# Decoder layer: self-attention, cross-attention, gated feed-forward with 16-bit quantised activations

A Trainium2 kernel in raw Bass, and a series of changes to it. Each change is traced through the code, then its result is given.

The kernel runs self-attention, cross-attention and a gated feed-forward over 4,096 tokens, taken as eight blocks of 512 in the feed-forward. In `project_gate` the sync engine loads a block into `hb`, ScalarE and VectorE round it to quantised steps, TensorE turns it into PSUM banks 6 and 7, and ScalarE copies it to `xqT` and to a reduced-format high part `xh`, whose remainder VectorE puts in `xl`. TensorE then forms the gate product in banks 0 to 5 from three high and low pairings, and ScalarE copies each bank into `raw`. `project_up` reuses `xqT` and stores part of the up projection in the DRAM tensor `ud`, which `down` loads again. Every engine has its own program, and counting semaphores, waited on with `wait_ge` or through `hold`, order the engines.

## The inputs

The reference program's inputs, by name, type and shape:

~~~text
x: float32 [4, 1024, 256]
ctx_1024: float32 [4, 154, 256]
L0_attn_Wq: float32 [256, 256]
L0_attn_bq: float32 [256]
L0_attn_Wk: float32 [256, 256]
L0_attn_bk: float32 [256]
L0_attn_Wv: float32 [256, 256]
L0_attn_bv: float32 [256]
L0_attn_Wo: float32 [256, 256]
L0_attn_bo: float32 [256]
L0_attn_dist_emb: float32 [73, 16]
L0_xattn_Wq: float32 [256, 256]
L0_xattn_bq: float32 [256]
L0_xattn_Wk: float32 [256, 256]
L0_xattn_bk: float32 [256]
L0_xattn_Wv: float32 [256, 256]
L0_xattn_bv: float32 [256]
L0_ffn_w_gate: float32 [768, 256]
L0_ffn_w_up: float32 [768, 256]
L0_ffn_w_down: float32 [256, 768]
~~~

## The kernel

This version passes the check below. Parts that the changes do not touch are left out, as marked.

~~~python
import concourse.bass as bass
from concourse import mybir
from contextlib import ExitStack
F32 = mybir.dt.float32
F32R = mybir.dt.float32r
BF16 = mybir.dt.bfloat16
ALU = mybir.AluOpType
ACT = mybir.ActivationFunctionType
AX = mybir.AxisListType
P = 128
B, L, D = 4, 1024, 256
N = B * L
NH, HD = 16, 16
LEFT, RIGHT = 64, 8
NJ = LEFT + RIGHT
G = 4
NIT = B * NH // G
HALF = 512
TL = L // P
PADL = P
TW = PADL + NJ + P
WIN = LEFT + P + RIGHT
ZL = LEFT
STEPS = 32
KR = 6 * HD
NP_BUF = 4
LC = 154
FI = 768
FT = FI // P
NBLK = N // HALF
NSC = 5
EPS = 1e-5
QMAX = 32767.0
U16 = 65536.0
TINY = 1e-12
MAGIC = 1.5 * 2.0 ** 23
RMAX = bass.bass_isa.ReduceOp.max
NR = 4
def self_attention(nc, sem, ad, xT, wqT, wkT, wvT, bq, bk, bv, emb, part_of_row, e_lo, e_hi, ident):
    NT = 2 * NIT
    QS = 3
    NW = 3
    NPR = 3
    NB = 3
    LEAD = 8
    CH = 16
    WRAP = RIGHT
    LP = 184
    NC = LP + NJ
    TWID = NC + P
    WID = 2 * P
    VW = HD + 1
    NEG = -3.0e38
    BLKS = 2 * B
    ROW_AT = {0: 0, 1: 1, 3: 2, 4: 3}
    OUT_AT, SHIFT_AT = 2, 5
    ctx = ExitStack()
    with ctx:
        def sb(name, shape, dt=F32):
            return ctx.enter_context(nc.sbuf_tensor(name, shape, dt))
        def dram(name, shape, dt=F32):
            return nc.dram_tensor(name, shape, dt, kind="Internal").ap()
# ... lines 63 to 66 left out
        psT = ctx.enter_context(nc.psum_tensor("scoresT", [P, NB, HALF], F32))
        psO = ctx.enter_context(nc.psum_tensor("attn_out", [P, HALF], F32))
        psX = ctx.enter_context(nc.psum_tensor("scores_for_max", [P, 2, L], F32))
# ... lines 70 to 133 left out
        with ExitStack() as early:
            def sbe(name, shape, dt=F32):
                return early.enter_context(nc.sbuf_tensor(name, shape, dt))
# ... lines 137 to 151 left out
        NCONST = 5 + 6
        A_OUT = (14, 9)
        order = [("row", T, j) for T in range(3) for j in range(4)] + [("shift", 0, 0)]
        FIRST = len(order)
# ... lines 156 to 166 left out
        def entries_to(*what):
            return entry[what] + 1
        def bank_of(n):
            return n % 2 if n < FIRST else (n - FIRST) % NB
        def reads_before(n):
            if n < FIRST:
                return max(0, n - 1)
            return max(FIRST, n - NB + 1)
# ... lines 175 to 181 left out
        def chunks_of(T, kt):
            first = CH * (T + 1) + LEAD + 2 * kt
            return [(c // CH, c % CH) for c in (first, first + 1) if c < CH * NT]
        def a_bank(n):
            return psT[:, NB - 1, :] if n % 2 == 0 else psO[:]
        def q_slot(i):
            return i % QS
        def q_loads(i):
            return 16 * 4 * (i // QS + 1)
        @block.sync
        def _(sp):
            def load_x(k):
                if k >= 2:
                    sp.wait_ge(a_full, 6 * (k - 1))
                sp.dma_start(xs[:, k % 2], xT[:, k * HALF:(k + 1) * HALF].rearrange("(c p) n -> p c n", p=P)).then_inc(a_x[k % 2], 16)
# ... lines 197 to 206 left out
            def store_part(k, n):
# ... lines 208 to 210 left out
                for gg in range(2):
                    dst = (qd, kd)[n // 2][4 * b + 2 * (n % 2) + gg].rearrange("t r h n -> (r h) t n")
                    src = part[gg * G * HD:(gg + 1) * G * HD, hf, n]
                    sp.dma_start(dst[:, :, cols], src).then_inc(a_out[hf], 16)
                    if n >= 2 and hf == 0:
                        sp.dma_start(dst[:, :, L:L + WRAP], src[:, :, 0:WRAP]).then_inc(a_out[hf], 16)
            def store_values(k):
                b, hf = k // 2, k % 2
                cols = slice(hf * HALF, (hf + 1) * HALF)
                sp.wait_ge(a_v, 2 * k + 2)
                sp.dma_start(vd[b, cols].rearrange("(t p) c -> p t c", p=P), vs[:, hf].rearrange("p t h r -> p t (h r)")).then_inc(a_out[hf], 16)
                if hf == 0:
                    sp.dma_start(vd[b, L:L + WRAP], vs[0:WRAP, hf, 0].rearrange("p h r -> p (h r)")).then_inc(a_out[hf], 16)
            def three(t, i, p0, p1, lo, hi):
                return t[i, p0:p1].rearrange("t r h n -> (t r) h n")[:, :, lo:hi]
# ... lines 226 to 246 left out
            def load_v(i):
                src = vd[i // 4, WRAP:WRAP + L, G * VW * (i % 4):G * VW * (i % 4 + 1)]
                sp.dma_start(vS[:, i % 2], src.rearrange("(t p) c -> p t c", p=P)).then_inc(ld_v[i % 2], 16)
# ... lines 250 to 262 left out
            def place_shift(T):
                sp.wait_ge(t_read, entries_to("shift", T, 0))
                for h in range(G):
                    sp.dma_start(qT[96:102, q_slot(T // 2), h, T % 2 * HALF:(T % 2 + 1) * HALF],
                                 sh[6 * h:6 * h + 6, T % 2]).then_inc(sh_in[T % 2], 16)
            def store_attn(T):
                sp.wait_ge(an_ready, T + 1)
                dst = ad[T // 2][T % 2 * HALF:(T % 2 + 1) * HALF, :].rearrange("(t p) n -> p t n", p=P)
                sp.dma_start(dst, an[:, T % 2]).then_inc(an_out[T % 2], 16)
# ... lines 272 to 351 left out
        def _(pool):
            small = [0]
            def link(ins):
                small[0] += 1
                ins.then_inc(m_small, 1)
                pool.wait_ge(m_small, small[0])
# ... lines 358 to 360 left out
            def low(k, n):
                hf = k % 2
                pool.wait_ge(a_mid, 4 * k + 1 + n)
                nc.gpsimd.tensor_tensor(part[:, hf, n, 2, :], rem[:, hf, n, :], part[:, hf, n, 1, :], ALU.subtract).then_inc(a_low, 1)
            def pad_row(T, j):
                pool.wait_ge(t_read, entries_to("row", T, j))
                nc.gpsimd.tensor_copy(rows[:, j, :, 0:LP], rows[:, j, :, LP:LP + 1].to_broadcast([P, G, LP])).then_inc(r_padded, 1)
            def cut_window(T):
                pool.wait_ge(m_top, T + 1)
                cut = win[:, T % NW, 0, :, 0:P - WRAP] if T % 2 == 0 else win[:, T % NW, 3, :, WID - WRAP:WID]
                nc.gpsimd.memset(cut, 0.0).then_inc(w_cut, 1)
# ... lines 372 to 417 left out
        def _(act):
# ... lines 419 to 425 left out
            def middle(k, n):
                hf = k % 2
                act.wait_ge(a_rem, 4 * k + 1 + n)
                nc.scalar.activation(part[:, hf, n, 1, :], rem[:, hf, n, :], ACT.Copy).then_inc(a_mid, 1)
            def take(*what):
                n = entry[what]
                act.wait_ge(t_full, n + 1)
                return psT[:, bank_of(n), :]
            def copy_row(T, j):
                bank = take("row", T, j)
                if T:
                    act.wait_ge(st_row[j], 16 * T)
                nc.scalar.activation(rows[:, j, :, LP:NC], bank[:, 0:G * NJ].rearrange("p (h n) -> p h n", h=G), ACT.Copy).then_inc(t_read, 1)
            def copy_shift(T):
                bank = take("shift", T, 0)
                if T >= 2:
                    act.wait_ge(sh_in[T % 2], 16 * G * (T // 2))
                nc.scalar.activation(sh[:, T % 2, :], bank[0:24], ACT.Copy).then_inc(t_read, 1)
            def copy_values(T):
                bank = take("out", T, 0)
                if T >= 2:
                    act.wait_ge(an_ready, T - 1)
                nc.scalar.activation(ov[:, T % 2, :], bank, ACT.Copy).then_inc(t_read, 1)
            def exps(T, kt, h):
                bank = take("score", T, G * kt + h)
# ... lines 451 to 454 left out
            def copy_out(T):
                act.wait_ge(pv_done, TL * (T + 1))
                nc.scalar.activation(ot[:], psO[:], ACT.Copy).then_inc(o_copied, 1)
            for k, n in steps:
                if n < 4:
# ... lines 460 to 482 left out
        def _(dve):
            small = [0]
            def link(ins):
                small[0] += 1
                ins.then_inc(s_dve, 1)
                dve.wait_ge(s_dve, small[0])
# ... lines 489 to 505 left out
            link(nc.vector.scalar_tensor_tensor(embS[:], embp[:, 2, :], prow[:, 2:3], embt[:, 0, :], ALU.mult, ALU.add))
            nc.vector.tensor_scalar(nidb[:], idf[:], -1.0, None, ALU.mult).then_inc(s_prep, 1)
            dve.wait_ge(s_ones, 1)
            def remainder(k, n):
# ... lines 510 to 513 left out
                nc.vector.scalar_tensor_tensor(rem[:, hf, n, :], a_bank(n), colc[:, n:n + 1], part[:, hf, n, 0, :],
                                               ALU.add, ALU.subtract).then_inc(a_rem, 1)
            def values(k, v):
                hf = k % 2
# ... lines 518 to 600 left out
            def bank_for(*what):
                n = entry[what]
                if reads_before(n):
                    pe.wait_ge(t_read, reads_before(n))
                return psT[:, bank_of(n), :]
# ... lines 606 to 709 left out
def decoder_rest(nc, sem, ad, x, ident, woT, bo, ctxT, xwq, xwkT, xwvT, xbq, xbk, xbv, w_up, w_gate, w_down, out):
    h2d = nc.dram_tensor("second_norm", [NBLK, HALF, D], F32, kind="Internal").ap()
    ud = nc.dram_tensor("up_raw", [NBLK, P, FT * HALF], F32, kind="Internal").ap()
    s_held = sem("f_held")
    def hold(eng, s, value):
        eng.wait_ge(s, value)
        eng.sem_inc(s_held, 1)
    def tokens(t, n):
        return t[bass.ds(n, 1)].rearrange("a (q p) d -> p (a q) d", p=P)
    with ExitStack() as ctx:
        def sb(name, shape, dt=F32):
            return ctx.enter_context(nc.sbuf_tensor(name, shape, dt))
# ... lines 722 to 737 left out
        ps = ctx.enter_context(nc.psum_tensor("banks", [P, 8, HALF], F32))
# ... lines 739 to 772 left out
        def norm_apply(dve, i, hf, h, to):
            hold(dve, l_rstd, i + 1)
            for q in range(4):
                last = nc.vector.tensor_scalar(to[:, q, :], h[:, q, :], mv[:, hf, q, 0:1], rstd[:, hf, q:q + 1],
                                               ALU.subtract, ALU.mult)
            return last
        def largest_of(dve, k):
            nc.vector.tensor_reduce(top[:, k:k + 1], amax[:, k, :], AX.X, ALU.max).then_inc(t_top, 1)
        def scale_of(dve, k, unit=1.0, coarse=None):
            dve.wait_ge(t_all, k + 1)
            largest = top_all[:, k:k + 1]
            if coarse is not None:
                nc.vector.tensor_tensor(largest, largest, coarse, ALU.mult).then_inc(t_coarse, 1)
                dve.wait_ge(t_coarse, 2)
            nc.vector.tensor_scalar(step[:, k:k + 1], largest, 1.0 / QMAX, TINY * unit, ALU.mult, ALU.max).then_inc(t_step, 1)
            dve.wait_ge(t_step, k + 1)
            nc.vector.reciprocal(inv[:, k:k + 1], step[:, k:k + 1]).then_inc(t_inv, 1)
            if coarse is not None:
                dve.wait_ge(t_inv, k + 1)
                nc.vector.tensor_tensor(inv[:, k:k + 1], inv[:, k:k + 1], coarse, ALU.mult).then_inc(t_inv, 1)
        def scale_pool(pool, k):
            pool.wait_ge(t_top, k + 1)
            nc.gpsimd.partition_all_reduce(top_all[:, k:k + 1], top[:, k:k + 1], P, RMAX).then_inc(t_all, 1)
        cross_attention(nc, sem, hold, tokens, ad, x, ident, woT, bo, ctxT, xwq, xwkT, xwvT, xbq, xbk, xbv,
                        w_up, w_gate, w_down, h2d, idf, wuT, wgT, wdT, neg_half, magic, s_half, amax, ps,
                        l_sum, norm_stats, norm_rstd, norm_scalar)
        with ExitStack() as feed:
            raw = feed.enter_context(nc.sbuf_tensor("raw", [P, NBLK, FT * HALF], F32))
            ub = feed.enter_context(nc.sbuf_tensor("ub", [P, 2, FT * HALF], F32))
            with ExitStack() as first:
                xqT = first.enter_context(nc.sbuf_tensor("xqT", [P, 2, NBLK, HALF], F32))
                project_gate(nc, sem, hold, tokens, h2d, idf, wgT, magic, step, inv, t_inv, ps, xqT, raw, amax, largest_of, scale_of, scale_pool)
                project_up(nc, sem, hold, wuT, ud, magic, step, inv, t_inv, ps, xqT, raw, ub, amax, largest_of, scale_of, scale_pool)
            down(nc, sem, hold, tokens, h2d, ud, wdT, magic, coarse, t_coarse, step, inv, t_inv, ps, raw, ub, amax,
                 largest_of, scale_of, scale_pool, l_sum, norm_stats, norm_rstd, norm_apply, out)
def cross_attention(nc, sem, hold, tokens, ad, x, ident, woT, bo, ctxT, xwq, xwkT, xwvT, xbq, xbk, xbv,
                    w_up, w_gate, w_down, h2d, idf, wuT, wgT, wdT, neg_half, magic, s_half, amax, ps,
                    l_sum, norm_stats, norm_rstd, norm_scalar):
    with ExitStack() as ctx:
        def sb(name, shape, dt=F32):
            return ctx.enter_context(nc.sbuf_tensor(name, shape, dt))
        wo = sb("wo", [P, 2, D])
        xq_w = sb("xq_w", [P, 2, D])
        xk_w = sb("xk_w", [P, 2, D])
        xv_w = sb("xv_w", [P, 2, D])
        bot = sb("bot", [P, D])
        bvt = sb("xbvt", [P, D])
        bqk = sb("bqk", [P, 4])
        cT = sb("cT", [P, 2, B, LC])
        kx = sb("kx", [P, 2, B, LC])
        kq = sb("kq", [P, 2, B, LC])
        kb = sb("kb", [1, B, LC])
        ones = sb("ones", [1, P])
        vx = sb("vx", [P, 2, B, D])
        at = sb("at", [P, 2, 4, D])
        xt = sb("xt", [P, 2, 4, D])
        atT = sb("atT", [P, 2, 2, HALF])
        h = sb("h", [P, 2, 4, D])
        h1 = sb("h1", [P, 2, 4, D])
        h1T = sb("h1T", [P, 2, 2, HALF])
        hr = sb("hr", [P, 2, 4, D])
        nm = sb("nm", [P, 2, 4])
# ... lines 835 to 879 left out
        NC_IN = 6
        TAIL = LC - P
        def front_norm(b, hf):
            return hf if isinstance(b, int) and b == 0 else 4 * b - 2 + hf
        def back_norm(b, hf, more):
            return 4 * b + 4 + hf if more else 4 * b + 2 + hf
        def run_steps(eng, step_of):
            step_of(0, False, True)
            step_of(1, True, True)
            with eng.Fori(2, B - 1) as b:
                step_of(b, True, True)
            step_of(B - 1, True, False)
        @block.sync
        def _(sp):
            sp.dma_start(cT[:].rearrange("p c b t -> p c (b t)"), ctxT.rearrange("(c p) n -> p c n", p=P)).then_inc(c_key, 16)
            sp.dma_start(xk_w[:], xwkT.rearrange("(c p) n -> p c n", p=P)).then_inc(c_key, 16)
            sp.dma_start(bqk[:, 0:2], xbq).then_inc(c_key, 16)
            sp.dma_start(bqk[:, 2:4], xbk).then_inc(c_key, 16)
            for to, w in ((xv_w, xwvT), (xq_w, xwq), (wo, woT)):
                sp.dma_start(to[:], w.rearrange("(c p) n -> p c n", p=P)).then_inc(c_in, 16)
            sp.dma_start(bvt[:], xbv).then_inc(c_in, 16)
            sp.dma_start(bot[:], bo).then_inc(c_in, 16)
            sp.dma_start(idf[:], ident).then_inc(c_in, 16)
            def load(b, before=True):
                for hf in range(2):
                    n = 2 * b + hf
                    if before:
                        hold(sp, d_t1, n - 1)
                        hold(sp, d_h1, n - 1)
                    for gr in range(4):
                        sp.dma_start(at[:, hf, :, gr * G * HD:(gr + 1) * G * HD],
                                     ad[bass.ds(4 * b + gr, 1), hf * HALF:(hf + 1) * HALF, :].rearrange(
                                         "a (q p) d -> p (a q) d", p=P)).then_inc(ld[hf], 16)
                    sp.dma_start(xt[:, hf], tokens(x, n)).then_inc(ld[hf], 16)
            def store(b):
                for hf in range(2):
                    hold(sp, d_h2, 2 * b + hf + 1)
                    sp.dma_start(tokens(h2d, 2 * b + hf), h2[:, hf]).then_inc(d_st[hf], 16)
            load(0, False)
            for j, w in enumerate((w_up, w_gate)):
                sp.dma_start(wn[j][:].rearrange("p (t d) -> p t d", d=D), w.rearrange("(t p) d -> p t d", p=P)).then_inc(w_in[j], 16)
            sp.dma_start(wn[2][:].rearrange("p (t d) -> p t d", d=FI), w_down.rearrange("(t p) d -> p t d", p=P)).then_inc(w_in[2], 16)
            load(1)
            with sp.Fori(2, B) as b:
                load(b)
                store(b - 2)
            store(B - 2)
            store(B - 1)
            for hf in range(2):
                sp.wait_ge(d_st[hf], 16 * B)
        @block.gpsimd
        def _(pool):
            nc.gpsimd.memset(magic[:, 0:1], MAGIC)
            nc.gpsimd.memset(magic[:, 1:2], -MAGIC)
            nc.gpsimd.memset(ones[:], 1.0)
            nc.gpsimd.memset(neg_half[:], -0.5).then_inc(s_half, 1)
            pool.wait_ge(s_half, 1)
            def front(b):
                for hf in range(2):
                    hold(pool, ld[hf], 16 * 5 * (b + 1))
                    nc.gpsimd.tensor_tensor(xt[:, hf], xt[:, hf], bot[:].unsqueeze(1).to_broadcast([P, 4, D]), ALU.add).then_inc(d_bo, 1)
                for hf in range(2):
                    norm_rstd(pool, front_norm(b, hf), hf)
            pool.wait_ge(c_in, 16 * NC_IN)
            front(0)
            with pool.Fori(0, B - 1) as b:
                front(b + 1)
                for hf in range(2):
                    norm_rstd(pool, back_norm(b, hf, True), 2 + hf)
            for hf in range(2):
                norm_rstd(pool, back_norm(B - 1, hf, False), 2 + hf)
        @block.scalar
        def _(act):
# ... lines 953 to 967 left out
            def copy_front(b, hf):
                hold(act, d_t1, 2 * b + hf + 1)
                nc.scalar.activation(atT[:, hf], ps[:, 2 * hf:2 * hf + 2, :], ACT.Copy).then_inc(d_atT, 1)
            def norm_back(b, again, more):
                for hf in range(2):
# ... lines 973 to 976 left out
            def step_of(b, before, more):
                for hf in range(2):
                    hold(act, d_t2, 2 * b + hf + 1)
                    nc.scalar.activation(h1T[:, hf], ps[:, 2 * hf:2 * hf + 2, :], ACT.Copy).then_inc(d_h1T, 1)
                for hf in range(2):
                    if before:
                        hold(act, l_sum, back_norm(b - 1, hf, True) + 1)
                    nc.scalar.activation(hr[:, hf], h1[:, hf], ACT.Copy).then_inc(d_hr, 1)
                if before:
                    norm_back(b - 1, not (isinstance(b, int) and b == 1), True)
# ... lines 987 to 995 left out
                for hf in range(2):
                    hold(act, d_t3, 2 * b + hf + 1)
                    nc.scalar.activation(eT[:, hf, 0, :], ps[:, 2 * hf, :], ACT.Copy)
                    nc.scalar.activation(eT[0:TAIL, hf, 1, :], ps[0:TAIL, 2 * hf + 1, :], ACT.Copy).then_inc(d_eT, 1)
                if more:
                    for hf in range(2):
# ... lines 1002 to 1007 left out
            for j, to in enumerate((wuT, wgT, wdT)):
                w = to[:].rearrange("p a b -> p (a b)")
                for k in range(3):
                    act.wait_ge(w_turn, 3 * j + k + 1)
                    nc.scalar.activation(w[:, k * HALF:(k + 1) * HALF], ps[:, (3 * j + k) % 4, :], ACT.Copy).then_inc(w_copy, 1)
            norm_back(B - 1, True, False)
        @block.vector
        def _(dve):
# ... lines 1016 to 1022 left out
            def dequantise(j):
# ... lines 1024 to 1033 left out
                dve.wait_ge(w_over, j + 1)
                nc.vector.tensor_scalar(wn[j][:], wn[j][:], MAGIC, MAGIC, ALU.add, ALU.subtract).then_inc(w_round, 1)
                dve.wait_ge(w_round, j + 1)
                nc.vector.tensor_tensor(v, v, ws[j][:].unsqueeze(2).to_broadcast([P, FT * D // 32, 32]),
                                        ALU.mult).then_inc(w_deq, 1)
            def largest(b):
                for hf in range(2):
                    n = 2 * b + hf
                    hold(dve, d_h2, n + 1)
                    nc.vector.tensor_reduce(amax[:, 0, bass.ds(n, 1)], h2[:, hf].rearrange("p q d -> p (q d)"), AX.X, ALU.max,
                                            apply_absolute_value=True).then_inc(d_am, 1)
# ... lines 1045 to 1178 left out
            for j in range(3):
                pe.wait_ge(w_deq, j + 1)
                for k in range(3):
                    bank = 3 * j + k
                    if bank >= 4:
                        pe.wait_ge(w_copy, bank - 3)
                    for u in range(4):
                        v = 4 * k + u
                        if j < 2:
                            c, t = v // FT, v % FT
                            src = wn[j][:, t * D + c * P:t * D + (c + 1) * P]
                        else:
                            t, c = v // 2, v % 2
                            src = wn[j][:, c * FI + t * P:c * FI + (t + 1) * P]
                        last = tr(ps[:, bank % 4, u * P:(u + 1) * P], src, idf[:])
                    last.then_inc(w_turn, 1)
def run_pairs(eng, body):
    body(0, 0, False)
    body(1, 1, False)
    with eng.Fori(1, NBLK // 2) as j:
        body(2 * j, 0, True)
        body(2 * j + 1, 1, True)
def run_kept_first(eng, body):
    body(0, NBLK - 2, 0, True)
    body(1, NBLK - 1, 1, True)
    with eng.Fori(0, NBLK // 2 - 1) as j:
        for par in range(2):
            body(2 * j + 2 + par, 2 * j + par, par)
def flat(t, n):
    return t[:, bass.ds(n, 1), :].rearrange("p a n -> p (a n)")
def project_gate(nc, sem, hold, tokens, h2d, idf, wgT, magic, step, inv, t_inv, ps, xqT, raw, amax, largest_of, scale_of, scale_pool):
    with ExitStack() as ctx:
        hb = ctx.enter_context(nc.sbuf_tensor("hb", [P, 2, 4, D], F32))
        wgh = ctx.enter_context(nc.sbuf_tensor("w_gate_high", [P, 2, FI], F32R))
        wgl = ctx.enter_context(nc.sbuf_tensor("w_gate_low", [P, 2, FI], F32R))
        xh = ctx.enter_context(nc.sbuf_tensor("x_high", [P, 2, 2, HALF], F32R))
        xl = ctx.enter_context(nc.sbuf_tensor("x_low", [P, 2, 2, HALF], F32R))
        f_ld = [sem(f"f_ld{j}") for j in range(2)]
        f_x = sem("f_x")
        f_xq = sem("f_xq")
        f_t = sem("f_t")
        f_xqT = sem("f_xqT")
        f_xl = sem("f_xl")
        f_wh = sem("f_wh")
        f_wl = sem("f_wl")
        f_g = sem("f_g")
        f_gc = sem("f_gc")
        f_ga = sem("f_ga")
        block = ctx.enter_context(nc.Block())
        @block.sync
        def _(sp):
            def load(n, par, before):
                if before:
                    hold(sp, f_t, n - 1)
                sp.dma_start(hb[:, par], tokens(h2d, n)).then_inc(f_ld[par], 16)
            run_pairs(sp, load)
        @block.gpsimd
        def _(pool):
            scale_pool(pool, 0)
            scale_pool(pool, 1)
        @block.scalar
        def _(act):
            nc.scalar.activation(wgh[:], wgT[:], ACT.Copy).then_inc(f_wh, 1)
            act.wait_ge(t_inv, 1)
            def quantise(n, par):
                hold(act, f_ld[par], 16 * (n // 2 + 1))
                nc.scalar.activation(hb[:, par], hb[:, par], ACT.Identity, bias=magic[:, 0:1], scale=inv[:, 0:1]).then_inc(f_x, 1)
            def copy(n, par):
                hold(act, f_t, n + 1)
                nc.scalar.activation(xh[:, par], ps[:, 6:8, :], ACT.Copy)
                nc.scalar.activation(xqT[:, :, bass.ds(n, 1), :].rearrange("p c a n -> p c (a n)"),
                                     ps[:, 6:8, :], ACT.Copy).then_inc(f_xqT, 1)
            def copy_gate(n):
                for m in range(FT):
                    hold(act, f_g, FT * n + m + 1)
                    nc.scalar.activation(raw[:, bass.ds(n, 1), m * HALF:(m + 1) * HALF].rearrange("p a n -> p (a n)"),
                                         ps[:, m, :], ACT.Copy).then_inc(f_gc, 1)
            quantise(0, 0)
            copy(0, 0)
            quantise(1, 1)
            copy(1, 1)
            with act.Fori(0, NBLK // 2 - 1) as j:
                for par in range(2):
                    quantise(2 * j + 2 + par, par)
                    copy_gate(2 * j + par)
                    copy(2 * j + 2 + par, par)
            copy_gate(NBLK - 2)
            copy_gate(NBLK - 1)
        @block.vector
        def _(dve):
            largest_of(dve, 0)
            scale_of(dve, 0)
            dve.wait_ge(f_wh, 1)
            nc.vector.tensor_tensor(wgl[:], wgT[:], wgh[:].bitcast(F32), ALU.subtract).then_inc(f_wl, 1)
            def quantise(n, par):
                hold(dve, f_x, n + 1)
                nc.vector.tensor_scalar(hb[:, par], hb[:, par], MAGIC, step[:, 0:1], ALU.subtract, ALU.mult).then_inc(f_xq, 1)
            def low_part(n, par):
                hold(dve, f_xqT, n + 1)
                nc.vector.tensor_tensor(xl[:, par], xqT[:, :, bass.ds(n, 1), :].rearrange("p c a n -> p c (a n)"),
                                        xh[:, par].bitcast(F32), ALU.subtract).then_inc(f_xl, 1)
            def largest(n):
                hold(dve, f_gc, FT * n + FT)
                nc.vector.tensor_reduce(amax[:, 1, bass.ds(n, 1)], flat(raw, n), AX.X, ALU.max,
                                        apply_absolute_value=True).then_inc(f_ga, 1)
            quantise(0, 0)
            low_part(0, 0)
            quantise(1, 1)
            low_part(1, 1)
            with dve.Fori(0, NBLK // 2 - 1) as j:
                for par in range(2):
                    quantise(2 * j + 2 + par, par)
                    low_part(2 * j + 2 + par, par)
                    largest(2 * j + par)
            largest(NBLK - 2)
            largest(NBLK - 1)
            dve.wait_ge(f_ga, NBLK)
            largest_of(dve, 1)
            scale_of(dve, 1)
        @block.tensor
        def _(pe):
            mm = nc.tensor.matmul
            def turn(n, par, before):
                hold(pe, f_xq, n + 1)
                if before:
                    hold(pe, f_xqT, n)
                for c in range(2):
                    for q in range(4):
                        last = nc.tensor.transpose(ps[:, 6 + c, q * P:(q + 1) * P], hb[:, par, q, c * P:(c + 1) * P], idf[:])
                last.then_inc(f_t, 1)
            def products(n, par, before):
                hold(pe, f_xl, n + 1)
                for m in range(FT):
                    if before:
                        hold(pe, f_gc, FT * (n - 1) + m + 1)
                    cols = slice(m * P, (m + 1) * P)
                    terms = [(w[:, c, cols], v[:, par, c]) for w, v in ((wgl, xh), (wgh, xl), (wgh, xh)) for c in range(2)]
                    for k, (w, v) in enumerate(terms):
                        last = mm(ps[:, m, :], w, v, start=(k == 0), stop=(k == len(terms) - 1))
                    last.then_inc(f_g, 1)
            turn(0, 0, False)
            turn(1, 1, True)
            pe.wait_ge(f_wl, 1)
            products(0, 0, False)
            turn(2, 0, True)
            products(1, 1, True)
            turn(3, 1, True)
            with pe.Fori(1, NBLK // 2 - 1) as j:
                for par in range(2):
                    products(2 * j + par, par, True)
                    turn(2 * j + 2 + par, par, True)
            products(NBLK - 2, 0, True)
            products(NBLK - 1, 1, True)
def project_up(nc, sem, hold, wuT, ud, magic, step, inv, t_inv, ps, xqT, raw, ub, amax, largest_of, scale_of, scale_pool):
    with ExitStack() as ctx:
        sg = ctx.enter_context(nc.sbuf_tensor("sg", [P, 2, FT * HALF], F32))
        u_full = sem("u_full")
        u_copied = sem("u_copied")
        u_max = sem("u_max")
        u_st = [sem(f"u_st{j}") for j in range(2)]
        g_r = sem("g_r")
        g_q = sem("g_q")
        g_sig = sem("g_sig")
        g_clip = sem("g_clip")
        g_sr = sem("g_sr")
        g_g2 = sem("g_g2")
        g_a2 = sem("g_a2")
        block = ctx.enter_context(nc.Block())
        @block.sync
        def _(sp):
            def store(n, par):
                hold(sp, u_copied, FT * n + FT)
                sp.dma_start(ud[bass.ds(n, 1)].rearrange("a p n -> (a p) n"), ub[:, par]).then_inc(u_st[par], 16)
            with sp.Fori(0, NBLK // 2 - 1) as j:
                for par in range(2):
                    store(2 * j + par, par)
            for par in range(2):
                sp.wait_ge(u_st[par], 16 * (NBLK // 2 - 1))
        @block.gpsimd
        def _(pool):
            scale_pool(pool, 2)
            scale_pool(pool, 3)
        @block.scalar
        def _(act):
            def round_gate(n):
                nc.scalar.activation(flat(raw, n), flat(raw, n), ACT.Identity, bias=magic[:, 0:1], scale=inv[:, 1:2]).then_inc(g_r, 1)
            def step_of(n, par, before, more=True):
                if more:
                    round_gate(n + 1)
                if before:
                    hold(act, u_st[par], 16 * (n // 2))
                    hold(act, u_max, n - 1)
                for m in range(FT):
                    if m == 0:
                        hold(act, g_q, n + 1)
                        if before:
                            hold(act, g_g2, n - 1)
                        nc.scalar.activation(sg[:, par], flat(raw, n), ACT.Sigmoid).then_inc(g_sig, 1)
                    if m == 3:
                        hold(act, g_clip, n + 1)
                        nc.scalar.activation(sg[:, par], sg[:, par], ACT.Identity, bias=magic[:, 0:1]).then_inc(g_sr, 1)
                    hold(act, u_full, FT * n + m + 1)
                    nc.scalar.activation(ub[:, par, m * HALF:(m + 1) * HALF], ps[:, m, :], ACT.Copy).then_inc(u_copied, 1)
            round_gate(0)
            step_of(0, 0, False)
            step_of(1, 1, False)
            with act.Fori(1, NBLK // 2 - 1) as j:
                step_of(2 * j, 0, True)
                step_of(2 * j + 1, 1, True)
            step_of(NBLK - 2, 0, True)
            step_of(NBLK - 1, 1, True, False)
        @block.vector
        def _(dve):
            def dequantise(n):
                hold(dve, g_r, n + 1)
                nc.vector.tensor_scalar(flat(raw, n), flat(raw, n), MAGIC, step[:, 1:2], ALU.subtract, ALU.mult).then_inc(g_q, 1)
            def largest_up(n, par):
                hold(dve, u_copied, FT * n + FT)
                nc.vector.tensor_reduce(amax[:, 3, bass.ds(n, 1)], ub[:, par], AX.X, ALU.max, apply_absolute_value=True).then_inc(u_max, 1)
            def step_of(n, par, before=True, more=True):
                hold(dve, g_sig, n + 1)
                w = sg[:, par]
                nc.vector.tensor_scalar(w, w, U16, U16 - 1.0, ALU.mult, ALU.min).then_inc(g_clip, 1)
                if more:
                    dequantise(n + 1)
                if before:
                    largest_up(n - 1, 1 - par)
                hold(dve, g_sr, n + 1)
                nc.vector.scalar_tensor_tensor(flat(raw, n), w, MAGIC, flat(raw, n), ALU.subtract, ALU.mult).then_inc(g_g2, 1)
                hold(dve, g_g2, n + 1)
                nc.vector.tensor_reduce(amax[:, 2, bass.ds(n, 1)], flat(raw, n), AX.X, ALU.max, apply_absolute_value=True).then_inc(g_a2, 1)
            dequantise(0)
            step_of(0, 0, False)
            step_of(1, 1)
            with dve.Fori(1, NBLK // 2 - 1) as j:
                step_of(2 * j, 0)
                step_of(2 * j + 1, 1)
            step_of(NBLK - 2, 0)
            step_of(NBLK - 1, 1, True, False)
            dve.wait_ge(g_a2, NBLK)
            largest_of(dve, 2)
            largest_up(NBLK - 1, 1)
            dve.wait_ge(u_max, NBLK)
            largest_of(dve, 3)
            scale_of(dve, 2, U16)
            scale_of(dve, 3)
        @block.tensor
        def _(pe):
            def products(n, before):
                for m in range(FT):
                    if before:
                        hold(pe, u_copied, FT * (n - 1) + m + 1)
                    for c in range(2):
                        last = nc.tensor.matmul(ps[:, m, :], wuT[:, c, m * P:(m + 1) * P],
                                                xqT[:, c, bass.ds(n, 1), :].rearrange("p a n -> p (a n)"), start=(c == 0), stop=(c == 1))
                    last.then_inc(u_full, 1)
            products(0, False)
            with pe.Fori(1, NBLK) as n:
                products(n, True)
def down(nc, sem, hold, tokens, h2d, ud, wdT, magic, coarse, t_coarse, step, inv, t_inv, ps, raw, ub, amax,
         largest_of, scale_of, scale_pool, l_sum, norm_stats, norm_rstd, norm_apply, out):
    with ExitStack() as ctx:
        work = ctx.enter_context(nc.sbuf_tensor("work", [P, 2, FT * HALF], F32))
        res = ctx.enter_context(nc.sbuf_tensor("res", [P, 2, 4, D], F32))
# ... lines 1443 to 1457 left out
        def _(sp):
            def load_up(n, par):
                hold(sp, p_o, n + 1)
                sp.dma_start(ub[:, par], ud[bass.ds(n, 1)].rearrange("a p n -> (a p) n")).then_inc(p_ld[par], 16)
            with sp.Fori(0, NBLK // 2 - 1) as j:
                for par in range(2):
                    load_up(2 * j + par, par)
            def load(n, par, before):
                if before:
                    hold(sp, o_fin, n - 1)
                    sp.dma_start(tokens(out, n - 2), res[:, par]).then_inc(o_st[par], 16)
                    hold(sp, o_st[par], 16 * (n // 2))
                sp.dma_start(res[:, par], tokens(h2d, n)).then_inc(o_ld[par], 16)
            run_pairs(sp, load)
            for par in range(2):
                sp.wait_ge(o_fin, NBLK - 1 + par)
                sp.dma_start(tokens(out, NBLK - 2 + par), res[:, par]).then_inc(o_st[par], 16)
            for par in range(2):
                sp.wait_ge(o_st[par], 8 * NBLK)
        @block.gpsimd
        def _(pool):
            scale_pool(pool, 4)
            run_pairs(pool, lambda n, par, before: norm_rstd(pool, 2 * NBLK + n, par))
        @block.scalar
        def _(act):
            def multiply(k, n, par, kept=False):
                nc.scalar.activation(flat(raw, n), flat(raw, n), ACT.Identity, bias=magic[:, 0:1], scale=inv[:, 2:3]).then_inc(p_g, 1)
                if not kept:
                    hold(act, p_ld[par], 16 * (n // 2 + 1))
                nc.scalar.activation(ub[:, par], ub[:, par], ACT.Identity, bias=magic[:, 0:1], scale=inv[:, 3:4]).then_inc(p_u, 1)
                if par == 0:
                    hold(act, p_g, k + 1)
                    nc.scalar.activation(flat(raw, n), flat(raw, n), ACT.Identity, bias=magic[:, 1:2]).then_inc(p_gi, 1)
            run_kept_first(act, multiply)
            act.wait_ge(t_inv, NSC + 1)
            with act.Fori(0, NBLK) as n:
                nc.scalar.activation(flat(raw, n), flat(raw, n), ACT.Identity, bias=magic[:, 0:1], scale=inv[:, 4:5]).then_inc(o_r, 1)
        @block.vector
        def _(dve):
            nc.vector.tensor_scalar(coarse[:], step[:, 2:3], step[:, 3:4], 1.0 / U16, ALU.mult, ALU.mult).then_inc(t_coarse, 1)
            def multiply(k, n, par, kept=False):
                if par == 0:
                    hold(dve, p_gi, k // 2 + 1)
                else:
                    hold(dve, p_g, k + 1)
                    nc.vector.tensor_scalar(flat(raw, n), flat(raw, n), MAGIC, None, ALU.subtract).then_inc(p_odd, 1)
                    hold(dve, p_odd, k // 2 + 1)
                hold(dve, p_u, k + 1)
                nc.vector.scalar_tensor_tensor(flat(raw, n), ub[:, par], MAGIC, flat(raw, n), ALU.subtract, ALU.mult).then_inc(p_o, 1)
                hold(dve, p_o, k + 1)
                nc.vector.tensor_reduce(amax[:, 4, bass.ds(n, 1)], flat(raw, n), AX.X, ALU.max, apply_absolute_value=True).then_inc(p_a, 1)
            run_kept_first(dve, multiply)
            dve.wait_ge(p_a, NBLK)
            dve.wait_ge(t_coarse, 1)
            largest_of(dve, 4)
            scale_of(dve, 4, 1.0, coarse[:])
            def down_in(n, par, before):
                hold(dve, o_r, n + 1)
                if before:
                    hold(dve, o_ps, n - 1)
                nc.vector.tensor_scalar(work[:, par], flat(raw, n), MAGIC, step[:, 4:5], ALU.subtract, ALU.mult).then_inc(o_q, 1)
            def finish(n, par):
                hold(dve, o_ps, n + 1)
                hold(dve, o_ld[par], 16 * (n // 2 + 1))
                r = res[:, par]
                nc.vector.tensor_tensor(r.rearrange("p q d -> p (q d)"), ps[:, 2 * par:2 * par + 2, :].rearrange("p a n -> p (a n)"),
                                        r.rearrange("p q d -> p (q d)"), ALU.add).then_inc(l_sum, 1)
                norm_stats(dve, 2 * NBLK + n, par, r)
                norm_apply(dve, 2 * NBLK + n, par, r, r).then_inc(o_fin, 1)
            down_in(0, 0, False)
            down_in(1, 1, False)
            finish(0, 0)
            with dve.Fori(1, NBLK // 2) as j:
                down_in(2 * j, 0, True)
                finish(2 * j - 1, 1)
                down_in(2 * j + 1, 1, True)
                finish(2 * j, 0)
            finish(NBLK - 1, 1)
        @block.tensor
        def _(pe):
            def products(n, par, before):
                hold(pe, o_q, n + 1)
                if before:
                    hold(pe, l_sum, 2 * NBLK + n - 1)
                for q in range(4):
                    for m in range(FT):
                        last = nc.tensor.matmul(ps[:, 2 * par + q // 2, (q % 2) * D:(q % 2 + 1) * D],
                                                work[:, par, m * HALF + q * P:m * HALF + (q + 1) * P], wdT[:, m, :],
                                                start=(m == 0), stop=(m == FT - 1))
                last.then_inc(o_ps, 1)
            run_pairs(pe, products)
def build(nc, xT, wqT, wkT, wvT, bq, bk, bv, emb, part_of_row, e_lo, e_hi, ident,
          x, woT, bo, ctxT, xwq, xwkT, xwvT, xbq, xbk, xbv, w_up, w_gate, w_down, out):
    with ExitStack() as sems:
        def sem(name):
            return sems.enter_context(nc.semaphore(name))
        ad = nc.dram_tensor("attn_all", [NIT, L, G * HD], F32, kind="Internal").ap()
        self_attention(nc, sem, ad, xT, wqT, wkT, wvT, bq, bk, bv, emb, part_of_row, e_lo, e_hi, ident)
        decoder_rest(nc, sem, ad, x, ident, woT, bo, ctxT, xwq, xwkT, xwvT, xbq, xbk, xbv, w_up, w_gate, w_down, out)
def kernel(**inputs):
# ... lines 1558 to 1566 left out
    def by_dim(w):
        return w.reshape(-1, 2, 2, G, HD).transpose(0, 1, 2, 4, 3).reshape(-1, D)
    arrays = {
        "xT": a["x"].reshape(N, D).T, "wqT": by_dim(a["L0_attn_Wq"].T), "wkT": by_dim(a["L0_attn_Wk"].T), "wvT": a["L0_attn_Wv"].T,
        "bq": by_dim(a["L0_attn_bq"]).reshape(2, P).T, "bk": by_dim(a["L0_attn_bk"]).reshape(2, P).T,
        "bv": np.broadcast_to(a["L0_attn_bv"], (P, D)), "emb": np.tile(e.T, (6, 1)), "part_of_row": part_of_row,
        "e_lo": np.tile(np.repeat(e[0], G), 2).reshape(P, 1), "e_hi": np.tile(np.repeat(e[NJ], G), 2).reshape(P, 1),
# ... lines 1574 to 1582 left out
    for name in arrays:
        arrays[name] = np.ascontiguousarray(arrays[name])
        args.append(nc.dram_tensor(name, arrays[name].shape, mybir.dt.from_np(arrays[name].dtype), kind="ExternalInput").ap())
    args.append(nc.dram_tensor("result", [NBLK, HALF, D], F32, kind="ExternalOutput").ap())
# ... lines 1587 to 1590 left out
~~~

## The check

Each version is built for the chip and then run in the instruction-level simulator with its race detector on. The run must end, and the outputs must be finite and agree with the reference within bounds. A version can fail by a data race (a PSUM bank conflict among them), a semaphore race, a deadlock, NaN or inf, wrong values, a read of memory that it has not written, or a refusal by the build. The simulator fills memory that was never written with NaN and refuses most reads of bytes that still belong to an earlier tile.

## Change 1, to the kernel above

~~~diff
--- before.py
+++ after.py
@@ -1311,10 +1311,9 @@
                 for m in range(FT):
                     if before:
                         hold(pe, f_gc, FT * (n - 1) + m + 1)
-                    cols = slice(m * P, (m + 1) * P)
-                    terms = [(w[:, c, cols], v[:, par, c]) for w, v in ((wgl, xh), (wgh, xl), (wgh, xh)) for c in range(2)]
-                    for k, (w, v) in enumerate(terms):
-                        last = mm(ps[:, m, :], w, v, start=(k == 0), stop=(k == len(terms) - 1))
+                    for c in range(2):
+                        last = mm(ps[:, m, :], wgT[:, c, m * P:(m + 1) * P],
+                                  xqT[:, c, bass.ds(n, 1), :].rearrange("p a n -> p (a n)"), start=(c == 0), stop=(c == 1))
                     last.then_inc(f_g, 1)
             turn(0, 0, False)
             turn(1, 1, True)
~~~

The change replaces the six matmuls per bank over wgh, wgl, xh and xl in project_gate by two matmuls that read wgT and xqT directly. Two things are to be checked: whether the hold on f_xl orders copy's write of block n of xqT before products(n) reads it, and whether each rewrite of xh[:, par] still follows low_part's read of it.

`copy(n, par)` writes block `n` of `xqT` and that activation raises `f_xqT` to `n + 1`. `low_part` then passes `hold(dve, f_xqT, n + 1)`, reads the block, and raises `f_xl` to `n + 1` on completion. `products` holds on that count, so the write of block `n` is complete before its matmuls. Each block has its own slice of `xqT`, which no later copy rewrites. `wgT` is only read here, and `pe.wait_ge(f_wl, 1)` stands behind ScalarE's and VectorE's reads of it. Each bank gets two matmuls, `start` at `c` = 0 and one `f_g` increment at the end, so `f_g` still rises by 6 per block.

`xh[:, par]` is next written by `copy(n + 2, par)`, which holds on `f_t` >= `n + 3`. `turn(n + 2)` gives that count, and it follows `products(n)` in TensorE's program. `products(n)` could start only with `f_xl` >= `n + 1`, when `low_part(n)` had finished its read. The rewrite therefore follows the read for every block.

Verdict: it passes the check.

Result: the version passed the check.

## Change 2, on top of change 1

~~~diff
--- before.py
+++ after.py
@@ -2,7 +2,6 @@
 from concourse import mybir
 from contextlib import ExitStack
 F32 = mybir.dt.float32
-F32R = mybir.dt.float32r
 BF16 = mybir.dt.bfloat16
 ALU = mybir.AluOpType
 ACT = mybir.ActivationFunctionType
@@ -1209,18 +1208,11 @@
 def project_gate(nc, sem, hold, tokens, h2d, idf, wgT, magic, step, inv, t_inv, ps, xqT, raw, amax, largest_of, scale_of, scale_pool):
     with ExitStack() as ctx:
         hb = ctx.enter_context(nc.sbuf_tensor("hb", [P, 2, 4, D], F32))
-        wgh = ctx.enter_context(nc.sbuf_tensor("w_gate_high", [P, 2, FI], F32R))
-        wgl = ctx.enter_context(nc.sbuf_tensor("w_gate_low", [P, 2, FI], F32R))
-        xh = ctx.enter_context(nc.sbuf_tensor("x_high", [P, 2, 2, HALF], F32R))
-        xl = ctx.enter_context(nc.sbuf_tensor("x_low", [P, 2, 2, HALF], F32R))
         f_ld = [sem(f"f_ld{j}") for j in range(2)]
         f_x = sem("f_x")
         f_xq = sem("f_xq")
         f_t = sem("f_t")
         f_xqT = sem("f_xqT")
-        f_xl = sem("f_xl")
-        f_wh = sem("f_wh")
-        f_wl = sem("f_wl")
         f_g = sem("f_g")
         f_gc = sem("f_gc")
         f_ga = sem("f_ga")
@@ -1238,14 +1230,12 @@
             scale_pool(pool, 1)
         @block.scalar
         def _(act):
-            nc.scalar.activation(wgh[:], wgT[:], ACT.Copy).then_inc(f_wh, 1)
             act.wait_ge(t_inv, 1)
             def quantise(n, par):
                 hold(act, f_ld[par], 16 * (n // 2 + 1))
                 nc.scalar.activation(hb[:, par], hb[:, par], ACT.Identity, bias=magic[:, 0:1], scale=inv[:, 0:1]).then_inc(f_x, 1)
             def copy(n, par):
                 hold(act, f_t, n + 1)
-                nc.scalar.activation(xh[:, par], ps[:, 6:8, :], ACT.Copy)
                 nc.scalar.activation(xqT[:, :, bass.ds(n, 1), :].rearrange("p c a n -> p c (a n)"),
                                      ps[:, 6:8, :], ACT.Copy).then_inc(f_xqT, 1)
             def copy_gate(n):
@@ -1268,27 +1258,18 @@
         def _(dve):
             largest_of(dve, 0)
             scale_of(dve, 0)
-            dve.wait_ge(f_wh, 1)
-            nc.vector.tensor_tensor(wgl[:], wgT[:], wgh[:].bitcast(F32), ALU.subtract).then_inc(f_wl, 1)
             def quantise(n, par):
                 hold(dve, f_x, n + 1)
                 nc.vector.tensor_scalar(hb[:, par], hb[:, par], MAGIC, step[:, 0:1], ALU.subtract, ALU.mult).then_inc(f_xq, 1)
-            def low_part(n, par):
-                hold(dve, f_xqT, n + 1)
-                nc.vector.tensor_tensor(xl[:, par], xqT[:, :, bass.ds(n, 1), :].rearrange("p c a n -> p c (a n)"),
-                                        xh[:, par].bitcast(F32), ALU.subtract).then_inc(f_xl, 1)
             def largest(n):
                 hold(dve, f_gc, FT * n + FT)
                 nc.vector.tensor_reduce(amax[:, 1, bass.ds(n, 1)], flat(raw, n), AX.X, ALU.max,
                                         apply_absolute_value=True).then_inc(f_ga, 1)
             quantise(0, 0)
-            low_part(0, 0)
             quantise(1, 1)
-            low_part(1, 1)
             with dve.Fori(0, NBLK // 2 - 1) as j:
                 for par in range(2):
                     quantise(2 * j + 2 + par, par)
-                    low_part(2 * j + 2 + par, par)
                     largest(2 * j + par)
             largest(NBLK - 2)
             largest(NBLK - 1)
@@ -1306,8 +1287,8 @@
                     for q in range(4):
                         last = nc.tensor.transpose(ps[:, 6 + c, q * P:(q + 1) * P], hb[:, par, q, c * P:(c + 1) * P], idf[:])
                 last.then_inc(f_t, 1)
-            def products(n, par, before):
-                hold(pe, f_xl, n + 1)
+            def products(n, before):
+                hold(pe, f_xqT, n + 1)
                 for m in range(FT):
                     if before:
                         hold(pe, f_gc, FT * (n - 1) + m + 1)
@@ -1317,17 +1298,16 @@
                     last.then_inc(f_g, 1)
             turn(0, 0, False)
             turn(1, 1, True)
-            pe.wait_ge(f_wl, 1)
-            products(0, 0, False)
+            products(0, False)
             turn(2, 0, True)
-            products(1, 1, True)
+            products(1, True)
             turn(3, 1, True)
             with pe.Fori(1, NBLK // 2 - 1) as j:
                 for par in range(2):
-                    products(2 * j + par, par, True)
+                    products(2 * j + par, True)
                     turn(2 * j + 2 + par, par, True)
-            products(NBLK - 2, 0, True)
-            products(NBLK - 1, 1, True)
+            products(NBLK - 2, True)
+            products(NBLK - 1, True)
 def project_up(nc, sem, hold, wuT, ud, magic, step, inv, t_inv, ps, xqT, raw, ub, amax, largest_of, scale_of, scale_pool):
     with ExitStack() as ctx:
         sg = ctx.enter_context(nc.sbuf_tensor("sg", [P, 2, FT * HALF], F32))
~~~

The change removes F32R, the buffers wgh, wgl, xh and xl, their instructions and the semaphores f_xl, f_wh and f_wl, and makes products hold on f_xqT. Two things are to be checked: whether f_xqT reaches n + 1 only once block n of xqT is written, and whether no remaining line depends on a removed name, buffer or semaphore.

`copy` now has one activation, which writes `xqT[:, :, bass.ds(n, 1), :]` and carries `.then_inc(f_xqT, 1)`. The Trainium skill, page "PSUM — Partial Sum Buffer", states that an increment attached to an engine instruction fires on its completion. ScalarE makes the eight copies in block order, so `f_xqT` at `n + 1` means that block `n` is written. `products(n)` needs `copy(n)`, which the prologue or an earlier ScalarE step issues before `copy_gate(n)`, so the wait closes no circle. `turn(n + 2)` needs `f_xq` >= `n + 3`, whose ScalarE part, `quantise(n + 2)`, also stands before `copy_gate(n)`.

The printed uses of `F32R` are the four removed allocations. `wgh`, `wgl`, `xh` and `xl` had their accesses in the removed activations, subtractions and `low_part`; the matmuls read `wgT` and `xqT`. Every wait on `f_xl`, `f_wh` and `f_wl` goes with its increment. `products` drops `par`, and all five calls pass two arguments. ScalarE's FIFO queue puts `copy(0, 0)` behind its writes of `wgT` in `cross_attention`, so `products(0, False)` reads written weights.

Verdict: it passes the check.

Result: the version passed the check.

## Change 3, to the kernel above

~~~diff
--- before.py
+++ after.py
@@ -1245,7 +1245,6 @@
                 nc.scalar.activation(hb[:, par], hb[:, par], ACT.Identity, bias=magic[:, 0:1], scale=inv[:, 0:1]).then_inc(f_x, 1)
             def copy(n, par):
                 hold(act, f_t, n + 1)
-                nc.scalar.activation(xh[:, par], ps[:, 6:8, :], ACT.Copy)
                 nc.scalar.activation(xqT[:, :, bass.ds(n, 1), :].rearrange("p c a n -> p c (a n)"),
                                      ps[:, 6:8, :], ACT.Copy).then_inc(f_xqT, 1)
             def copy_gate(n):
~~~

The change removes from copy in project_gate the activation that copies ps[:, 6:8, :] into xh[:, par], leaving the copy into xqT. Two things are to be checked: whether f_xqT reaches n + 1 only after every read of ps[:, 6:8, :] for block n, and whether xh[:, par] holds block n's written values when low_part and products read it.

In `copy` the one activation left reads `ps[:, 6:8, :]`, writes block `n` of `xqT` and raises `f_xqT`. No other line of `project_gate` reads those banks, so `f_xqT` at `n + 1` still means that every read for block `n` is finished. `turn(n + 1)` holds on that count before it writes banks 6 and 7, so the first place holds.

The names of `xh` that remain are its allocation as `x_high`, the operand `xh[:, par].bitcast(F32)` in `low_part`, and the pairs in `products`. The allocation writes nothing, and both other places read. The removed activation was the only write, so `xh[:, 0]` and `xh[:, 1]` hold no value of any block.

`copy(0, 0)` raises `f_xqT` to 1, VectorE passes `hold(dve, f_xqT, n + 1)` in `low_part(0, 0)`, and its `tensor_tensor` reads `xh[:, 0]`. TensorE's first read waits for `f_xl` >= 1, which that same instruction would give, so `low_part(0, 0)` is met first. It reads bytes that this tensor never received, whatever an earlier tensor left there. On a chip, `wgl` would multiply those stale bytes.

Verdict: it reads memory that it has not written, or goes out of bounds.

Result: the version read memory that it had not written, or went out of bounds.

~~~text
RuntimeError: Attempt to read data for sbuf tensor x_high (id: 102) accessed memory that's potentially conflicting with
  - part (line 136, 
~~~
